# A change to a kernel

A Trainium2 kernel in raw Bass. Each change is traced through the code before it is run; then its result is given, and at the end why.

## The inputs

From the reference program:

~~~python
kernel_name = 'mk_conv_preact_d1_conv_nchw256_61aab5'
_drawn_inputs = setup_inputs
def setup_inputs(seed: int = 0):
    np.random.seed(seed)
    _w = jnp.asarray
    def _rec_inputs():
        import jax
        import jax.numpy as jnp
        _gk = jax.random.key(seed)
        x = -0.0002928 + 1 * jax.random.normal(jax.random.fold_in(_gk, 1), (4, 256, 64, 64), jnp.float32)
        return x
    x = _rec_inputs()
    def _L0_conv_setup():
        import jax, jax.numpy as jnp
        import numpy as np
        B, C, H, W = (4, 256, 64, 64)
        CQ = C // 4
        key = jax.random.key(seed)
        k1, k2, k3, k4, k5 = jax.random.split(key, 5)
        x = jax.random.normal(k1, (B, C, H, W), dtype=jnp.float32)
        Wq = jax.random.normal(k2, (CQ, C), dtype=jnp.float32) * (1.0 / np.sqrt(C))
        Wk = jax.random.normal(k3, (CQ, C), dtype=jnp.float32) * (1.0 / np.sqrt(C))
        Wv = jax.random.normal(k4, (C, C), dtype=jnp.float32) * (1.0 / np.sqrt(C))
        gamma = jax.random.normal(k5, (1,), dtype=jnp.float32)
        return {'x': x, 'Wq': Wq, 'Wk': Wk, 'Wv': Wv, 'gamma': gamma}
    _L0_conv_all = _L0_conv_setup()
    _L0_conv_in = {k: v for k, v in _L0_conv_all.items() if k in ('Wq', 'Wk', 'Wv', 'gamma', )}
    del _L0_conv_all
    return {
        "x": x,
        "L0_conv_Wq": _L0_conv_in["Wq"],
        "L0_conv_Wk": _L0_conv_in["Wk"],
        "L0_conv_Wv": _L0_conv_in["Wv"],
        "L0_conv_gamma": _L0_conv_in["gamma"],
    }
def setup_inputs(seed=0):
    import zlib
    import numpy as np
    out = dict(_drawn_inputs(seed))
    spreads = {}
    factors = {}
    for name, (base, spread) in spreads.items():
        noise = np.random.default_rng([zlib.crc32(name.encode()), seed]).standard_normal(out[name].shape)
        drawn = base * np.exp(spread * noise) if base else spread * noise
        out[name] = jnp.asarray(drawn.astype(out[name].dtype))
    for name, factor in factors.items():
        out[name] = (out[name] * factor).astype(out[name].dtype)
    return out
~~~

## The kernel

This version passes the check below. Parts that the changes do not touch are left out, as marked.

~~~python
import concourse.bass as bass
from concourse import mybir
from contextlib import ExitStack
def groupnorm_attention(nc, x, wqT, wkT, wvT, gamma, out):
    f32, f16, i32 = mybir.dt.float32, mybir.dt.float16, mybir.dt.int32
    ALU, ACT, AX = mybir.AluOpType, mybir.ActivationFunctionType, mybir.AxisListType
    BATCH, C, N = x.shape
    P = 128
    H = C // P
    CQ = wqT.shape[1]
    CH = 512
    NCH = N // CH
    T = N // P
    NPC = 4
    PC = N // NPC
    MT = CH // P
    GRP = 4
    RING = 2 * GRP
    VW = C + 2 + C
    VL0 = C + 2
    GN = 8
    NG = 32 // GN
    PROJ = NCH + T
# ... lines 24 to 31 stand in the diff
    xv = x.rearrange("b (h p) n -> b p h n", p=P)
    ov = out.rearrange("b (h p) n -> b p h n", p=P)
    with ExitStack() as ctx:
        def sb(name, shape, dt):
            return ctx.enter_context(nc.sbuf_tensor(name, shape, dt))
# ... lines 37 to 46 stand in the diff
        wqk = sb("wqk", [P, H, P], f32)
        wv = sb("wv", [P, H, C], f32)
        wqkh = sb("wqkh", [P, H, P], f16)
        wqkl = sb("wqkl", [P, H, P], f16)
        wvh = sb("wvh", [P, H, C], f16)
# ... lines 52 to 70 stand in the diff
        cm = sb("cm", [P, 32], f32)
        cv = sb("cv", [P, 32], f32)
        tm = sb("tm", [P, NG, GN], f32)
        tv = sb("tv", [P, NG, GN], f32)
        gmean = sb("gmean", [P, NG], f32)
        gvar = sb("gvar", [P, NG], f32)
        gr = sb("gr", [P, NG], f32)
        gt = sb("gt", [P, NG], f32)
        bm = sb("bm", [P, NG, GN], f32)
        br = sb("br", [P, NG, GN], f32)
        nmean = sb("nmean", [P, 32], f32)
        nrstd = sb("nrstd", [P, 32], f32)
        rscale = sb("rscale", [P, H], f32)
        rbias = sb("rbias", [P, H], f32)
        O = ctx.enter_context(nc.psum_tensor("O", [P, MT, 512], f32))
        S = ctx.enter_context(nc.psum_tensor("S", [P, 2, 512], f32))
        ST = ctx.enter_context(nc.psum_tensor("ST", [P, 2, 512], f32))
# ... lines 88 to 94 stand in the diff
        w_split = sem("w_split")
        w_hi = sem("w_hi")
        xin_read = sem("xin_read")
        res_coefs = sem("res_coefs")
        coef_step = sem("coef_step")
        coefs_ready = sem("coefs_ready")
        x0_normal = sem("x0_normal")
        xn_ready = sem("xn_ready")
        xh_ready = sem("xh_ready")
        xl_ready = [sem("xl_ready0"), sem("xl_ready1")]
        xl_turn = sem("xl_turn")
# ... lines 106 to 117 stand in the diff
        o_ready = sem("o_ready")
        rden_ready = sem("rden_ready")
        osb_ready = sem("osb_ready")
        ot_ready = sem("ot_ready")
        res_ready = sem("res_ready")
        out_ready = sem("out_ready")
        block = ctx.enter_context(nc.Block())
        ds = bass.ds
        @block.sync
        def _(sp):
            for q in range(4):
                sp.dma_start(x0[:, :, q * N // 4:(q + 1) * N // 4],
                             xv[0, :, :, q * N // 4:(q + 1) * N // 4]).then_inc(x0_in[q], 16)
            sp.dma_start(wqk[:, :, 0:CQ], wqT.rearrange("(h p) q -> p h q", p=P)).then_inc(w_in, 16)
            sp.dma_start(wqk[:, :, CQ:P], wkT.rearrange("(h p) q -> p h q", p=P)).then_inc(w_in, 16)
            sp.dma_start(wv[:, :, :], wvT.rearrange("(h p) v -> p h v", p=P)).then_inc(w_in, 16)
            sp.dma_start(gam[:, :], gamma).then_inc(w_in, 16)
            with sp.Fori(0, BATCH) as b:
# ... lines 136 to 156 stand in the diff
                        sp.dma_start(ov[b, :, :, ds(j * CH, CH)], RES[:, :, :]).then_inc(out_stored, 16)
# ... lines 158 to 197 stand in the diff
                mm(O[:, i, 0:C + 1], ph, V[:, ds(t * VW, C + 1)], start=first, stop=False)
# ... lines 199 to 259 stand in the diff
                    pe.wait_ge(osb_ready, c * MT + i + 1)
# ... lines 261 to 268 stand in the diff
                    for k in range(MT):
                        i = MT * r + k
                        n = ds(i * CH, CH)
                        for h in range(H):
                            pe.wait_ge(xl_ready[h], b * NPC + 2 * r + k // 2 + 1)
                        pe.wait_ge(proj_bank_free, b * PROJ + i + 1)
                        for h in range(H):
                            mm(O[:, k, :], wqkh[:, h, :], XH[:, h, n], start=h == 0, stop=False)
                            mm(O[:, k, :], wqkl[:, h, :], XH[:, h, n], start=False, stop=False)
                            m = mm(O[:, k, :], wqkh[:, h, :], XL[:, h, n], start=False, stop=h == H - 1)
                        m.then_inc(proj_ready, 1)
                def values(i, k, lag):
                    pe.wait_ge(proj_bank_free, b * PROJ + NCH + i + MT - lag + 1)
                    for h in range(H):
                        xh, xl = XH[:, h, ds(i * P, P)], XL[:, h, ds(i * P, P)]
                        mm(O[:, k, 0:C], xh, wvh[:, h, :], start=h == 0, stop=False)
                        mm(O[:, k, 0:C], xh, wvl[:, h, :], start=False, stop=False)
                        m = mm(O[:, k, 0:C], xl, wvh[:, h, :], start=False, stop=h == H - 1)
                    m.then_inc(proj_ready, 1)
                for half in range(2):
                    with pe.Fori(half * NCH // 2, (half + 1) * NCH // 2) as r:
                        for k in range(MT):
# ... lines 291 to 354 stand in the diff
            for q in range(NPC):
                act.wait_ge(x0_normal, q + 1)
                for h in range(H):
                    nc.scalar.copy(XH[:, h, q * PC:(q + 1) * PC], x0[:, h, q * PC:(q + 1) * PC]).then_inc(xh_ready, 1)
            with act.Fori(0, BATCH) as b:
                def round_values(i, k):
                    act.wait_ge(proj_ready, b * PROJ + NCH + i + 1)
                    nc.scalar.copy(V[:, ds(i * VW, C)], O[:, k, 0:C]).then_inc(proj_hi, 1)
                with act.Fori(0, NCH // MT) as r:
                    for k in range(MT):
                        i = MT * r + k
                        n = ds(i * CH, CH)
                        act.wait_ge(proj_ready, b * PROJ + i + 1)
# ... lines 368 to 384 stand in the diff
                    chunk(b, j, True, True)
                chunk(b, NCH - 1, False, True)
        @block.vector
        def _(dve):
            ve = nc.vector
            def stepper(n, before):
                done = [before]
                def step(ins):
                    done[0] += 1
                    ins.then_inc(coef_step, 1)
                    dve.wait_ge(coef_step, n * COEF + done[0])
                return step, done
            def group_variances(n):
                step, done = stepper(n, 0)
                for h in range(H):
                    last = ve.bn_aggr(mv[:, h, :], stats[:, h, :, :].rearrange("p a b -> p (a b)"))
                step(last)
                ve.tensor_copy(cm[:, 0:H], mv[:, :, 0])
                step(ve.tensor_copy(cv[:, 0:H], mv[:, :, 1]))
                flat = "p a b -> p (a b)"
                ve.transpose(tm[:, :, :].rearrange(flat), cm[:, :])
                step(ve.transpose(tv[:, :, :].rearrange(flat), cv[:, :]))
                step(ve.tensor_reduce(gmean[:, :], tm[:, :, :], axis=AX.X, op=ALU.add))
                step(ve.tensor_scalar(gmean[:, :], gmean[:, :], 1.0 / GN, None, ALU.mult))
                spread = gmean[:, :].unsqueeze(2).to_broadcast([P, NG, GN])
                ve.tensor_copy(bm[:, :, :], spread)
                step(ve.tensor_tensor(tm[:, :, :], tm[:, :, :], spread, ALU.subtract))
                step(ve.tensor_tensor(tm[:, :, :], tm[:, :, :], tm[:, :, :], ALU.mult))
                step(ve.tensor_tensor(tv[:, :, :], tv[:, :, :], tm[:, :, :], ALU.add))
                step(ve.tensor_reduce(gvar[:, :], tv[:, :, :], axis=AX.X, op=ALU.add))
                step(ve.tensor_scalar(gvar[:, :], gvar[:, :], 1.0 / GN, EPS, ALU.mult, ALU.add))
                assert done[0] == COEF_VAR
            def inverse_roots(n):
# ... lines 418 to 420 left out
                                      ALU.logical_shift_right))
                step(ve.tensor_scalar(gr[:, :].bitcast(i32), gt[:, :].bitcast(i32), -1.0, float(RSQRT_GUESS),
                                      ALU.mult, ALU.add))
                for _ in range(3):
                    step(ve.scalar_tensor_tensor(gt[:, :], gr[:, :], -0.5, gr[:, :], ALU.mult, ALU.mult))
                    step(ve.tensor_tensor(gt[:, :], gt[:, :], gvar[:, :], ALU.mult))
                    step(ve.scalar_tensor_tensor(gr[:, :], gt[:, :], 1.5, gr[:, :], ALU.add, ALU.mult))
                ve.transpose(nmean[:, :], bm[:, :, :].rearrange(flat))
                step(ve.tensor_copy(br[:, :, :], gr[:, :].unsqueeze(2).to_broadcast([P, NG, GN])))
                assert done[0] == COEF
# ... lines 431 to 493 stand in the diff
                    dve.wait_ge(rden_ready, c * MT + i + 1)
# ... lines 495 to 511 stand in the diff
            ve.memset(rden[:, 3:4], 0.0).then_inc(out_ready, 2)
            for q in range(NPC):
                dve.wait_ge(x0_in[q], 16)
                for a in range(q * PC // CH, (q + 1) * PC // CH):
                    for h in range(H):
                        last = ve.bn_stats(stats[:, h, a, :], x0[:, h, a * CH:(a + 1) * CH])
            last.then_inc(xin_read, 1)
            dve.wait_ge(xin_read, 2)
            group_variances(0)
            inverse_roots(0)
            dve.wait_ge(coefs_ready, 1)
            for q in range(NPC + 1):
                if q < NPC:
                    for h in range(H):
                        last = normalise(x0[:, h, q * PC:(q + 1) * PC], x0[:, h, q * PC:(q + 1) * PC], h)
                    last.then_inc(x0_normal, 1)
                if q > 0:
                    dve.wait_ge(xh_ready, 2 * q)
                    cols = slice((q - 1) * PC, q * PC)
                    ve.tensor_tensor(XL[:, 0, cols], x0[:, 0, cols], XH[:, 0, cols],
                                     ALU.subtract).then_inc(xl_ready[0], 1)
                if q == 0:
                    dve.wait_ge(w_hi, 1)
                    ve.tensor_tensor(wqkl[:, :, :], wqk[:, :, :], wqkh[:, :, :], ALU.subtract).then_inc(w_split, 1)
                    ve.tensor_tensor(wvl[:, :, :], wv[:, :, :], wvh[:, :, :], ALU.subtract).then_inc(w_split, 1)
            with dve.Fori(0, BATCH) as b:
                def split_values(i, k):
                    dve.wait_ge(proj_hi, b * PROJ + NCH + i + 1)
                    ve.tensor_tensor(V[:, ds(i * VW + VL0, C)], O[:, k, 0:C], V[:, ds(i * VW, C)],
                                     ALU.subtract).then_inc(proj_bank_free, 1)
                with dve.Fori(0, NCH // MT) as r:
                    for k in range(MT):
# ... lines 544 to 565 stand in the diff
                                        ALU.mult, ALU.mult).then_inc(res_coefs, 1)
                with dve.Fori(0, NPC) as j:
                    chunk(b, j, True, False)
                chunk(b, NPC, True, True, coefs=True)
                with dve.Fori(NPC + 1, NCH - 1) as j:
                    chunk(b, j, True, True)
                chunk(b, NCH - 1, False, True)
def kernel(**inputs):
    import numpy as np
# ... lines 575 to 592 left out
~~~

## The check

Each version is built for the chip and then run in the instruction-level simulator with its race detector on. The run must end, and the outputs must be finite and agree with the reference within bounds. A version can fail by a data race, a semaphore race, a deadlock, NaN or inf, wrong values, a read of memory that it has not written, or a refusal by the build. The simulator fills memory that was never written with NaN and refuses most reads of bytes that still belong to an earlier tile.

## Change 1, to the kernel above

~~~diff
--- before.py
+++ after.py
@@ -24,8 +24,8 @@
     VR = 3
     EPS = 1e-5
     SHIFT = 8.0
-    ROWM = 64.0
     RSQRT_GUESS = 0x5F3759DF
+    DSUB = 2
     COEF = 22
     COEF_VAR = 10
     assert 2 * CQ == P and C == H * P and T == 32 and NCH == 8 and T == VR * NCH + 8
@@ -37,10 +37,8 @@
         def sem(name):
             return ctx.enter_context(nc.semaphore(name))
         F1 = sb("F1", [P, N], f16)
-        F2 = sb("F2", [P, N], f16)
         G1 = sb("G1", [P, N], f16)
-        G2 = sb("G2", [P, N], f16)
-        FL = sb("FL", [CQ, N], f16)
+        FGL = sb("FGL", [P, N], f16)
         V = sb("V", [P, T * VW], f16)
         XH = sb("XH", [P, H, N], f16)
         XL = sb("XL", [P, H, N], f16)
@@ -52,19 +50,19 @@
         wvl = sb("wvl", [P, H, C], f16)
         gam = sb("gam", [P, 1], f32)
         ident = sb("ident", [P, P], f32)
-        ident16 = sb("ident16", [P, P], f16)
-        PF = sb("PF", [P, RING, CH], f32)
+        ones = sb("ones", [P, P], f32)
+        SC = sb("SC", [P, T * CH], f32)
         PH = sb("PH", [P, RING, CH], f16)
         PL = sb("PL", [P, RING, CH], f16)
         OSB = sb("OSB", [P, MT, C], f32)
         RES = sb("RES", [P, H, CH], f32)
-        x0 = sb("x0", [P, H, N], f32)
+        x0 = SC[:, 0:H * N].rearrange("p (h n) -> p h n", h=H)
         xin = sb("xin", [P, H, PC], f32)
         xin_res = sb("xin_res", [P, H, CH], f32)
-        XNF = sb("XNF", [P, H, PC], f32)
-        mx = sb("mx", [P, MT, NCH], f32)
+        MX = sb("MX", [P, CH], f32)
         mxc = sb("mxc", [P, MT], f32)
-        mpair = sb("mpair", [P, MT, 2], f16)
+        diag = sb("diag", [P, MT, P], f32)
+        MB = sb("MB", [P, CH], f32)
         rden = sb("rden", [P, MT], f32)
         stats = sb("stats", [P, H, NCH, 6], f32)
         mv = sb("mv", [P, H, 2], f32)
@@ -88,7 +86,9 @@
         w_in = sem("w_in")
         x0_in = [sem(f"x0_in{i}") for i in range(4)]
         xin_in = sem("xin_in")
+        load_turn = sem("load_turn")
         res_in = sem("res_in")
+        fl_moved = [sem("fl_moved0"), sem("fl_moved1")]
         fg_moved = [sem("fg_moved0"), sem("fg_moved1")]
         out_stored = sem("out_stored")
         consts = sem("consts")
@@ -106,12 +106,18 @@
         proj_ready = sem("proj_ready")
         proj_hi = sem("proj_hi")
         proj_bank_free = sem("proj_bank_free")
-        st_ready = sem("st_ready")
-        st_bank_free = sem("st_bank_free")
-        max_step = sem("max_step")
-        mpair_ready = sem("mpair_ready")
-        mrow_psum = sem("mrow_psum")
-        mrow_ready = sem("mrow_ready")
+        store_turn = sem("store_turn")
+        s_stored = sem("s_stored")
+        s_maxed = sem("s_maxed")
+        maxt_ready = sem("maxt_ready")
+        mxc_ready = sem("mxc_ready")
+        diag_ready = sem("diag_ready")
+        mb_psum = sem("mb_psum")
+        mb_ready = sem("mb_ready")
+        sub_turn = sem("sub_turn")
+        sub_first = sem("sub_first")
+        sub_ready = sem("sub_ready")
+        weighed = sem("weighed")
         s_ready = sem("s_ready")
         exp_done = sem("exp_done")
         pl_ready = sem("pl_ready")
@@ -136,21 +142,19 @@
                 for half in range(2):
                     sp.wait_ge(proj_bank_free, b * PROJ + 4 + 4 * (half + 1))
                     cols = slice(half * N // 2, (half + 1) * N // 2)
-                    sp.dma_start(F1[CQ:P, cols], FL[:, cols]).then_inc(fg_moved[half], 16)
-                    sp.dma_start(F2[CQ:P, cols], F1[0:CQ, cols]).then_inc(fg_moved[half], 16)
+                    sp.dma_start(F1[CQ:P, cols], FGL[0:CQ, cols]).then_inc(fl_moved[half], 16)
                     sp.dma_start(G1[0:CQ, cols], G1[CQ:P, cols]).then_inc(fg_moved[half], 16)
+                    sp.wait_ge(fl_moved[half], 16 * (b + 1))
+                    sp.dma_start(FGL[0:CQ, cols], FGL[CQ:P, cols]).then_inc(fg_moved[half], 16)
                 after = sp.snap((b + 1) % BATCH)
                 for norm in range(2):
                     with sp.Fori(norm * NPC, (norm + 1) * NPC) as j:
                         c = b * NCH + j
                         sp.wait_ge(res_ready, 2 * c + 1)
                         sp.dma_start(xin_res[:, :, :], xv[b, :, :, ds(j * CH, CH)]).then_inc(res_in, 16)
-                        if norm:
-                            sp.wait_ge(xin_read, b * NPC + NPC + 2)
-                            sp.wait_ge(xn_ready, b * NPC + j - NPC + 1)
-                        else:
-                            sp.wait_ge(xn_ready, b * NPC + 1)
-                            sp.wait_ge(xin_read, b * NPC + j + 2)
+                        sp.wait_ge(xin_read, b * NPC + (NPC if norm else j) + 2)
+                        sp.sem_inc(load_turn, 1)
+                        sp.wait_ge(xl_ready[1], b * NPC + (j if norm else NPC))
                         sp.dma_start(xin[:, :, :],
                                      xv[after, :, :, ds((j - norm * NPC) * PC, PC)]).then_inc(xin_in, 16)
                         sp.wait_ge(out_ready, 2 * c + 4)
@@ -158,40 +162,43 @@
             sp.wait_ge(out_stored, 16 * BATCH * NCH + 1)
         @block.gpsimd
         def _(pool):
-            pool.memset(F2[0:CQ, :], 0.0).then_inc(consts, 1)
-            pool.memset(G2[0:CQ, :], 0.0).then_inc(consts, 1)
             pool.memset(V[:, :].rearrange("p (t w) -> p t w", w=VW)[:, :, C:C + 1], 1.0).then_inc(consts, 1)
+            pool.memset(ones[:, :], 1.0).then_inc(consts, 1)
             pool.memset(ident[:, :], 0.0).then_inc(consts, 1)
-            pool.memset(ident16[:, :], 0.0).then_inc(consts, 1)
-            pool.wait_ge(consts, 5)
-            pool.memset(F2[0:2, :], 1.0).then_inc(consts, 1)
-            pool.wait_ge(consts, 6)
-            pool.memset(F2[0:1, :], ROWM).then_inc(consts, 1)
-            for m in (ident, ident16):
-                pool.affine_select(out=m[:, :], in_=m[:, :], compare_op=ALU.not_equal, fill=1.0,
-                                   base=0, pattern=[[-1, P]], channel_multiplier=1).then_inc(consts, 1)
+            pool.wait_ge(consts, 3)
+            pool.affine_select(out=ident[:, :], in_=ident[:, :], compare_op=ALU.not_equal, fill=1.0,
+                               base=0, pattern=[[-1, P]], channel_multiplier=1).then_inc(consts, 1)
             for q in range(NPC):
                 pool.wait_ge(xh_ready, 2 * q + 2)
                 cols = slice(q * PC, (q + 1) * PC)
                 pool.tensor_tensor(XL[:, 1, cols], x0[:, 1, cols], XH[:, 1, cols], ALU.subtract).then_inc(xl_ready[1], 1)
-            with pool.Fori(1, BATCH + 1) as b:
-                with pool.Fori(0, NPC) as j:
-                    for h in range(H):
-                        pool.wait_ge(xh_ready, 2 * (b * NPC + j) + h + 1)
-                        pool.sem_inc(xl_turn, 1)
-                        cols = ds(j * PC, PC)
-                        pool.tensor_tensor(XL[:, h, cols], XNF[:, h, :], XH[:, h, cols],
-                                           ALU.subtract).then_inc(xl_ready[h], 1)
+            def low_input(b, piece):
+                for h in range(H):
+                    pool.wait_ge(xh_ready, 2 * (NPC * (b + 1) + piece) + h + 1)
+                    pool.sem_inc(xl_turn, 1)
+                    cols = ds(piece * PC, PC)
+                    pool.tensor_tensor(XL[:, h, cols], xin[:, h, :], XH[:, h, cols],
+                                       ALU.subtract).then_inc(xl_ready[h], 1)
+            def subtract_maxima(c):
+                pool.wait_ge(mb_ready, c + 1)
+                pool.sem_inc(sub_turn, 1)
+                for t in range(DSUB, T):
+                    tile = SC[:, t * CH:(t + 1) * CH]
+                    pool.tensor_tensor(tile, tile, MB[:, :], ALU.subtract).then_inc(sub_ready, 1)
+            with pool.Fori(0, BATCH) as b:
+                with pool.Fori(0, NPC + 1) as j:
+                    subtract_maxima(b * NCH + j)
+                with pool.Fori(NPC + 1, NCH) as j:
+                    subtract_maxima(b * NCH + j)
+                    low_input(b, j - NPC - 1)
+                low_input(b, NPC - 1)
         @block.tensor
         def _(pe):
             mm = nc.tensor.matmul
-            def transposed_scores(j, i, q, sigma, bank):
-                pe.wait_ge(st_bank_free, sigma + 1)
-                mm(ST[:, bank, :], G1[:, ds(j * CH + i * P, P)], F1[:, ds(q * CH, CH)],
-                   start=True, stop=True).then_inc(st_ready, 1)
-            def scores(j, t, bank):
+            def scores(j, c, t, bank):
+                pe.wait_ge(s_stored, c * T + t + 1)
                 mm(S[:, bank, :], F1[:, ds(t * P, P)], G1[:, ds(j * CH, CH)], start=True, stop=False)
-                mm(S[:, bank, :], F2[:, ds(t * P, P)], G2[:, ds(j * CH, CH)],
+                mm(S[:, bank, :], F1[0:CQ, ds(t * P, P)], FGL[0:CQ, ds(j * CH, CH)],
                    start=False, stop=True).then_inc(s_ready, 1)
             def weigh(t, slot, i, first=False, last=False):
                 ph = PH[:, slot, i * P:(i + 1) * P]
@@ -199,61 +206,69 @@
                 mm(O[:, i, 0:C], ph, V[:, ds(t * VW + VL0, C)], start=False, stop=False)
                 return mm(O[:, i, 0:C + 1], PL[:, slot, i * P:(i + 1) * P], V[:, ds(t * VW, C + 1)],
                           start=False, stop=last)
-            def maxima_to_rows(c):
-                pe.wait_ge(mpair_ready, c + 1)
+            def transpose_maxima(c, outputs):
+                pe.wait_ge(out_ready, 2 * outputs + 2)
+                pe.wait_ge(s_maxed, c * T + T)
                 for i in range(MT):
-                    m = mm(ST[0:2, 0, i * P:(i + 1) * P], mpair[:, i, :], ident16[:, :], start=True, stop=True)
-                m.then_inc(mrow_psum, 1)
-            def group(j, c, g, half, first=False, st=0):
+                    m = nc.tensor.transpose(ST[:, 0, i * P:(i + 1) * P], MX[:, i * P:(i + 1) * P], ident[:, :])
+                m.then_inc(maxt_ready, 1)
+            def spread_maxima(c):
+                pe.wait_ge(diag_ready, c + 1)
+                mm(ST[:, 1, :], ones[:, :], diag[:, :, :].rearrange("p i n -> p (i n)"),
+                   start=True, stop=True).then_inc(mb_psum, 1)
+            def group(j, c, g, half, ahead, first=False):
                 for k in range(GRP):
                     t = GRP * g + k
-                    tau = c * T + t
-                    pe.wait_ge(exp_done, tau + GRP - 1)
-                    scores(j, t + GRP, k % 2)
-                    pe.wait_ge(pl_ready, tau + 1)
+                    for n, (s, bank) in enumerate(ahead[k]):
+                        if n == 0:
+                            scores(j + 1, c + 1, s, bank)
+                    pe.wait_ge(pl_ready, c * T + t + 1)
                     for i in range(MT):
                         if not (first and k == 0 and i == 0):
-                            weigh(t, half * GRP + k, i, first=first and k == 0)
-                        if first and st and k == 0 and i % 2:
-                            pe.wait_ge(out_ready, 2 * c + 1 + i // 2)
-                        if st == 2 and i % 2:
-                            w = 2 * k + i // 2
-                            transposed_scores(j + 1, w % MT, 2 * g + w // MT,
-                                              (c + 1) * T + 2 * t + i // 2, i // 2)
-                        if st == 1 and i == 1:
-                            transposed_scores(j + 1, k, g + 2, (c + 1) * T + RING + t, k % 2)
+                            w = weigh(t, half * GRP + k, i, first=first and k == 0)
+                        if i == 1:
+                            for s, bank in ahead[k][1:]:
+                                scores(j + 1, c + 1, s, bank)
+                    w.then_inc(weighed, 1)
             def first_weights(c):
                 pe.wait_ge(pl_ready, c * T + 1)
                 weigh(0, 0, 0, first=True)
             def chunk(b, j, more):
                 c = b * NCH + j
-                group(j, c, 0, 0, first=True, st=2 * more)
-                group(j, c, 1, 1, st=2 * more)
+                none = [[]] * GRP
+                group(j, c, 0, 0, [[(k, k % 2)] for k in range(GRP)] if more else none, first=True)
+                group(j, c, 1, 1, [[(GRP + 2 * k, 0), (GRP + 2 * k + 1, 1)] for k in range(GRP)] if more else none)
                 with pe.Fori(1, T // RING - 1) as p:
-                    group(j, c, 2 * p, 0, st=1 * more)
-                    group(j, c, 2 * p + 1, 1, st=1 * more)
+                    for half in range(2):
+                        g = 2 * p + half
+                        group(j, c, g, half, [[(GRP * g + GRP + k, k % 2)] for k in range(GRP)] if more else none)
                 for k in range(GRP):
                     t = T - RING + k
-                    if more and k == 2:
-                        maxima_to_rows(c + 1)
-                    pe.wait_ge(exp_done, c * T + t + GRP - 1)
-                    scores(j, t + GRP, k % 2)
+                    if more and k < 3:
+                        scores(j + 1, c + 1, T - GRP + (0, 1, 3)[k], (0, 1, 1)[k])
+                    if more and k == 3:
+                        transpose_maxima(c + 1, c)
                     pe.wait_ge(pl_ready, c * T + t + 1)
                     for i in range(MT):
-                        weigh(t, k, i)
+                        w = weigh(t, k, i)
+                        if more and k == 1 and i == 1:
+                            scores(j + 1, c + 1, T - GRP + 2, 0)
+                    w.then_inc(weighed, 1)
                 for i in range(MT):
                     for k in range(GRP):
                         t = T - GRP + k
                         if i == 0:
                             pe.wait_ge(pl_ready, c * T + t + 1)
                         w = weigh(t, GRP + k, i, last=k == GRP - 1)
+                        if i == MT - 1 and k < GRP - 1:
+                            w.then_inc(weighed, 1)
                     w.then_inc(o_ready, 1)
-                    if more:
-                        if i == 0:
-                            pe.wait_ge(mrow_ready, c + 2)
-                        pe.wait_ge(exp_done, c * T + T + i - 1)
-                        scores(j + 1, i, i % 2)
-                pe.wait_ge(out_ready, 2 * c + 2)
+                    if more and i == 0:
+                        spread_maxima(c + 1)
+                if more:
+                    pe.wait_ge(mb_ready, c + 2)
+                else:
+                    pe.wait_ge(out_ready, 2 * c + 2)
                 for i in range(MT):
                     if more and i == MT - 1:
                         first_weights(c + 1)
@@ -261,8 +276,10 @@
                     for h in range(H):
                         m = nc.tensor.transpose(ST[:, h, i * P:(i + 1) * P], OSB[:, i, h * P:(h + 1) * P],
                                                 ident[:, :])
+                        if (i, h) == (0, 0):
+                            m.then_inc(weighed, 1)
                 m.then_inc(ot_ready, 1)
-            pe.wait_ge(consts, 9)
+            pe.wait_ge(consts, 4)
             pe.wait_ge(w_split, 2)
             with pe.Fori(0, BATCH) as b:
                 with pe.Fori(0, NCH // MT) as r:
@@ -291,64 +308,86 @@
                             if k < VR:
                                 values(VR * r + k, k, VR)
                             if k == 0:
-                                pe.wait_ge(out_ready, 2 * NCH * b + 2)
-                                pe.wait_ge(fg_moved[half], 48 * (b + 1))
-                            transposed_scores(0, k, r, b * NCH * T + MT * r + k, k % 2)
+                                pe.wait_ge(fg_moved[half], 32 * (b + 1))
+                            scores(0, b * NCH, MT * r + k, k % 2)
                 for i in range(4):
-                    values(VR * NCH + i, i, VR)
-                maxima_to_rows(b * NCH)
-                for k in range(GRP):
-                    if k % 2 == 0:
-                        values(VR * NCH + 4 + k, k, MT)
-                        values(VR * NCH + 5 + k, k + 1, MT)
-                    if k == 0:
-                        pe.wait_ge(mrow_ready, b * NCH + 1)
-                    if k >= 2:
-                        pe.wait_ge(exp_done, b * NCH * T + k - 1)
-                    if k == GRP - 1:
-                        pe.wait_ge(proj_bank_free, (b + 1) * PROJ + MT)
-                    scores(0, k, k % 2)
+                    values(VR * NCH + i, i, VR if i < VR else MT)
+                transpose_maxima(b * NCH, b * NCH)
+                values(VR * NCH + 4, 0, MT)
+                values(VR * NCH + 5, 1, MT)
+                spread_maxima(b * NCH)
+                values(VR * NCH + 6, 2, MT)
+                values(VR * NCH + 7, 3, MT)
+                pe.wait_ge(proj_bank_free, (b + 1) * PROJ + MT)
                 first_weights(b * NCH)
                 with pe.Fori(0, NCH - 1) as j:
                     chunk(b, j, True)
                 chunk(b, NCH - 1, False)
         @block.scalar
         def _(act):
-            def exps(c, g, half, k):
-                act.wait_ge(s_ready, c * T + GRP * g + k + 1)
-                slot = half * GRP + k
-                nc.scalar.activation(PH[:, slot, :], S[:, k % 2, :], ACT.Exp, bias=SHIFT)
-                nc.scalar.activation(PF[:, slot, :], S[:, k % 2, :], ACT.Exp, bias=SHIFT).then_inc(exp_done, 1)
+            def exps(c, t, slot):
+                act.wait_ge(weighed, c * T + t + 1)
+                tile = SC[:, ds(t * CH, CH)]
+                nc.scalar.activation(PH[:, slot, :], tile, ACT.Exp, bias=SHIFT)
+                nc.scalar.activation(tile, tile, ACT.Exp, bias=SHIFT).then_inc(exp_done, 1)
+            def store(c, t, bank, used=True):
+                if used:
+                    act.wait_ge(pl_ready, (c - 1) * T + t + 1)
+                act.wait_ge(s_ready, c * T + t + 1)
+                act.sem_inc(store_turn, 1)
+                nc.scalar.activation(SC[:, ds(t * CH, CH)], S[:, bank, :], ACT.Copy).then_inc(s_stored, 1)
+            def later_exps(c, t, slot):
+                act.wait_ge(sub_ready, (T - DSUB) * c + t - DSUB + 2)
+                exps(c, t, slot)
+            def copy_maxima(c):
+                act.wait_ge(sub_ready, (T - DSUB) * c + 1)
+                act.wait_ge(mb_psum, c + 1)
+                nc.scalar.copy(MB[:, :], ST[:, 1, :]).then_inc(mb_ready, 1)
+            def first_exps(c, t):
+                if t < DSUB:
+                    act.wait_ge(sub_first, DSUB * c + t + 1)
+                    exps(c, t, t)
+                else:
+                    later_exps(c, t, t)
             def chunk(b, j, more, norm):
                 c = b * NCH + j
                 for k in range(GRP):
-                    exps(c, 1, 1, k)
+                    later_exps(c, GRP + k, GRP + k)
+                    if more:
+                        store(c + 1, k, k % 2)
+                for k in range(GRP):
+                    later_exps(c, RING + k, k)
+                    if more:
+                        store(c + 1, GRP + 2 * k, 0)
+                    if k == GRP - 1:
+                        later_exps(c, RING + GRP, GRP)
+                    if more:
+                        store(c + 1, GRP + 2 * k + 1, 1)
                 with act.Fori(1, T // RING - 1) as p:
-                    for k in range(GRP):
-                        exps(c, 2 * p, 0, k)
-                    for k in range(GRP):
-                        exps(c, 2 * p + 1, 1, k)
-                for k in range(GRP):
-                    exps(c, NCH - 2, 0, k)
-                for k in range(GRP):
-                    exps(c, NCH - 1, 1, k)
+                    for k in range(RING):
+                        later_exps(c, RING * p + GRP + 1 + k, (GRP + 1 + k) % RING)
+                        if more:
+                            store(c + 1, RING * p + GRP + k, k % 2)
+                for k in range(GRP):
+                    if k < GRP - 1:
+                        later_exps(c, T - GRP + 1 + k, GRP + 1 + k)
+                    if more:
+                        store(c + 1, T - GRP + k, k % 2)
+                act.wait_ge(res_coefs, b + 1)
+                act.wait_ge(res_in, 16 * (c + 1))
+                act.wait_ge(out_stored, 16 * c + 1)
+                for h in range(H):
+                    nc.scalar.activation(RES[:, h, :], xin_res[:, h, :], ACT.Identity,
+                                         scale=rscale[:, h:h + 1], bias=rbias[:, h:h + 1]).then_inc(res_ready, 1)
                 if more:
-                    act.wait_ge(mrow_psum, c + 2)
-                    nc.scalar.copy(G2[0:2, ds((j + 1) * CH, CH)], ST[0:2, 0, :]).then_inc(mrow_ready, 1)
-                for k in range(GRP):
-                    if k < 2:
-                        if k == 0:
-                            act.wait_ge(res_coefs, b + 1)
-                            act.wait_ge(res_in, 16 * (c + 1))
-                            act.wait_ge(out_stored, 16 * c + 1)
-                        nc.scalar.activation(RES[:, k, :], xin_res[:, k, :], ACT.Identity,
-                                             scale=rscale[:, k:k + 1], bias=rbias[:, k:k + 1]).then_inc(res_ready, 1)
-                    elif norm:
+                    copy_maxima(c + 1)
+                for k in range(GRP):
+                    if norm and k >= 2:
                         if k == 2:
                             act.wait_ge(xn_ready, b * NPC + j - NPC + 2)
-                        nc.scalar.copy(XH[:, k - 2, ds((j - NPC) * PC, PC)], XNF[:, k - 2, :]).then_inc(xh_ready, 1)
-                    if more:
-                        exps(c + 1, 0, 0, k)
+                        nc.scalar.copy(XH[:, k - 2, ds((j - NPC) * PC, PC)], xin[:, k - 2, :]).then_inc(xh_ready, 1)
+                    if more:
+                        first_exps(c + 1, k)
             act.wait_ge(w_in, 64)
             nc.scalar.copy(wqkh[:, :, :], wqk[:, :, :])
             nc.scalar.copy(wvh[:, :, :], wv[:, :, :]).then_inc(w_hi, 1)
@@ -368,17 +407,20 @@
                         nc.scalar.copy(F1[0:CQ, n], O[0:CQ, k, :])
                         nc.scalar.copy(G1[CQ:P, n], O[CQ:P, k, :]).then_inc(proj_hi, 1)
                 with act.Fori(0, NCH) as r:
-                    for k in range(VR):
-                        round_values(VR * r + k, k)
+                    for k in range(MT):
+                        if k < VR:
+                            round_values(VR * r + k, k)
+                        store(b * NCH, MT * r + k, k % 2, used=False)
                 for i in range(4):
                     round_values(VR * NCH + i, i)
-                act.wait_ge(mrow_psum, b * NCH + 1)
-                nc.scalar.copy(G2[0:2, 0:CH], ST[0:2, 0, :]).then_inc(mrow_ready, 1)
-                for k in range(GRP):
-                    if k % 2 == 0:
-                        round_values(VR * NCH + 4 + k, k)
-                        round_values(VR * NCH + 5 + k, k + 1)
-                    exps(b * NCH, 0, 0, k)
+                round_values(VR * NCH + 4, 0)
+                round_values(VR * NCH + 5, 1)
+                copy_maxima(b * NCH)
+                round_values(VR * NCH + 6, 2)
+                first_exps(b * NCH, 0)
+                round_values(VR * NCH + 7, 3)
+                for k in range(1, GRP):
+                    first_exps(b * NCH, k)
                 with act.Fori(0, NPC) as j:
                     chunk(b, j, True, False)
                 with act.Fori(NPC, NCH - 1) as j:
@@ -431,63 +473,78 @@
                 ve.transpose(nrstd[:, :], br[:, :, :].rearrange(flat)).then_inc(coefs_ready, 1)
             def normalise(dst, src, h):
                 return ve.tensor_scalar(dst, src, nmean[:, h:h + 1], nrstd[:, h:h + 1], ALU.subtract, ALU.mult)
-            def maxima(i, q, sigma, bank):
-                dve.wait_ge(st_ready, sigma + 1)
-                ve.tensor_reduce(mx[:, i, ds(q, 1)], ST[:, bank, :], axis=AX.X, op=ALU.max).then_inc(st_bank_free, 1)
-            def max_pair(c):
-                dve.wait_ge(st_bank_free, 2 + (c + 1) * T)
-                ve.tensor_reduce(mxc[:, :], mx[:, :, :], axis=AX.X, op=ALU.max).then_inc(max_step, 1)
-                dve.wait_ge(max_step, 2 * c + 1)
-                ve.tensor_scalar(mpair[:, :, 0], mxc[:, :], -1.0 / ROWM, None, ALU.mult).then_inc(max_step, 1)
-                dve.wait_ge(max_step, 2 * c + 2)
-                ve.scalar_tensor_tensor(mpair[:, :, 1], mpair[:, :, 0], -ROWM, mxc[:, :],
-                                        ALU.mult, ALU.subtract).then_inc(mpair_ready, 1)
-            def low_part(c, g, half, k):
-                dve.wait_ge(exp_done, c * T + GRP * g + k + 1)
-                slot = half * GRP + k
-                ve.tensor_tensor(PL[:, slot, :], PF[:, slot, :], PH[:, slot, :], ALU.subtract).then_inc(pl_ready, 1)
+            def maximum(c, t, first=False):
+                dve.wait_ge(s_stored, c * T + t + 3)
+                tile = SC[:, ds(t * CH, CH)]
+                if first:
+                    ve.tensor_copy(MX[:, :], tile).then_inc(s_maxed, 1)
+                else:
+                    dve.wait_ge(s_maxed, c * T + t)
+                    ve.tensor_tensor(MX[:, :], tile, MX[:, :], ALU.max).then_inc(s_maxed, 1)
+            def max_diagonals(c):
+                dve.wait_ge(maxt_ready, c + 1)
+                ve.tensor_reduce(mxc[:, :], ST[:, 0, :].rearrange("p (i n) -> p i n", n=P), axis=AX.X,
+                                 op=ALU.max).then_inc(mxc_ready, 1)
+                dve.wait_ge(mxc_ready, c + 1)
+                ve.tensor_tensor(diag[:, :, :], ident[:, :].unsqueeze(1).to_broadcast([P, MT, P]),
+                                 mxc[:, :].unsqueeze(2).to_broadcast([P, MT, P]),
+                                 ALU.mult).then_inc(diag_ready, 1)
+            def subtract_first(c):
+                dve.wait_ge(mb_ready, c + 1)
+                for t in range(DSUB):
+                    tile = SC[:, t * CH:(t + 1) * CH]
+                    ve.tensor_tensor(tile, tile, MB[:, :], ALU.subtract).then_inc(sub_first, 1)
+            def low_part(c, t, slot):
+                dve.wait_ge(exp_done, c * T + t + 1)
+                ve.tensor_tensor(PL[:, slot, :], SC[:, ds(t * CH, CH)], PH[:, slot, :],
+                                 ALU.subtract).then_inc(pl_ready, 1)
+            def piece_statistics(j, a):
+                for h in range(H):
+                    last = ve.bn_stats(stats[:, h, ds(2 * j + a, 1), :], xin[:, h, a * CH:(a + 1) * CH])
+                return last
             def chunk(b, j, more, norm, coefs=False):
                 c = b * NCH + j
-                for g in range(2):
-                    for k in range(GRP):
-                        w = 2 * (GRP * g + k)
+                for k in range(GRP):
+                    low_part(c, GRP + k, GRP + k)
+                    if more:
+                        maximum(c + 1, k, first=k == 0)
+                if coefs:
+                    group_variances(b + 1)
+                for k in range(GRP):
+                    low_part(c, RING + k, k)
+                    if more:
+                        maximum(c + 1, GRP + 2 * k)
+                    if k == GRP - 1:
+                        low_part(c, RING + GRP, GRP)
+                    if more:
+                        maximum(c + 1, GRP + 2 * k + 1)
+                with dve.Fori(1, T // RING - 1) as p:
+                    for k in range(RING):
+                        low_part(c, RING * p + GRP + 1 + k, (GRP + 1 + k) % RING)
                         if more:
-                            maxima(w % MT, w // MT, (c + 1) * T + w, 0)
-                        low_part(c, g + 1, (g + 1) % 2, k)
-                        if more:
-                            maxima(w % MT + 1, w // MT, (c + 1) * T + w + 1, 1)
-                with dve.Fori(1, T // RING - 1) as p:
-                    for half in range(2):
-                        g = 2 * p + half
-                        for k in range(GRP):
-                            if more:
-                                maxima(k, g + 2, (c + 1) * T + RING + GRP * g + k, k % 2)
-                            low_part(c, g + 1, 1 - half, k)
+                            maximum(c + 1, RING * p + GRP + k)
+                if not norm:
+                    dve.wait_ge(xin_in, 16 * (c + 1))
+                    piece_statistics(j, 0)
+                for k in range(GRP):
+                    if k < GRP - 1:
+                        low_part(c, T - GRP + 1 + k, GRP + 1 + k)
+                    if more:
+                        maximum(c + 1, T - GRP + k)
                 if more:
-                    max_pair(c + 1)
-                n = NPC * (b + 1) + j - NPC
-                for k in range(GRP):
-                    if coefs and k == 0:
-                        dve.wait_ge(xin_read, NPC * b + 2 + NPC)
-                    if coefs and k == 1:
-                        group_variances(b + 1)
-                    if coefs and k == GRP - 1:
+                    max_diagonals(c + 1)
+                if norm:
+                    if coefs:
                         inverse_roots(b + 1)
-                    low_part(c, NCH - 1, 1, k)
-                    if k == (GRP - 1 if norm else 0):
-                        dve.wait_ge(xin_in, 16 * (c + 1))
-                    if k in (0, GRP - 1) and not norm:
-                        a = k // (GRP - 1)
-                        for h in range(H):
-                            last = ve.bn_stats(stats[:, h, ds(2 * j + a, 1), :], xin[:, h, a * CH:(a + 1) * CH])
-                        if a == 1:
-                            last.then_inc(xin_read, 1)
-                    if k == GRP - 1 and norm:
-                        dve.wait_ge(coefs_ready, b + 2)
-                        dve.wait_ge(xl_ready[1], n)
-                        for h in range(H):
-                            last = normalise(XNF[:, h, :], xin[:, h, :], h)
-                        last.then_inc(xn_ready, 1)
+                    dve.wait_ge(coefs_ready, b + 2)
+                    dve.wait_ge(xin_in, 16 * (c + 1))
+                    for h in range(H):
+                        last = normalise(xin[:, h, :], xin[:, h, :], h)
+                    last.then_inc(xn_ready, 1)
+                else:
+                    piece_statistics(j, 1).then_inc(xin_read, 1)
+                if more:
+                    subtract_first(c + 1)
                 for i in range(MT):
                     dve.wait_ge(o_ready, c * MT + i + 1)
                     ve.reciprocal(rden[:, i:i + 1], O[:, i, C:C + 1]).then_inc(rden_ready, 1)
@@ -495,17 +552,18 @@
                     ve.tensor_scalar(OSB[:, i, :], O[:, i, 0:C], rden[:, i:i + 1], gam[:, :],
                                      ALU.mult, ALU.mult).then_inc(osb_ready, 1)
                     if more and i < MT - 1:
-                        low_part(c + 1, 0, 0, i)
+                        low_part(c + 1, i, i)
                 dve.wait_ge(res_ready, 2 * c + 3)
                 dve.wait_ge(ot_ready, c + 1)
                 for h in range(H):
                     ve.tensor_tensor(RES[:, h, :], ST[:, h, :], RES[:, h, :], ALU.add).then_inc(out_ready, 1)
                 if more:
-                    low_part(c + 1, 0, 0, MT - 1)
-            ve.memset(cm[:, :], 0.0).then_inc(st_bank_free, 1)
-            ve.memset(cv[:, :], 1.0).then_inc(st_bank_free, 1)
-            for k in range(MT):
-                ve.memset(mpair[:, k, :], 0.0).then_inc(proj_bank_free, 1)
+                    low_part(c + 1, MT - 1, MT - 1)
+            ve.memset(cm[:, :], 0.0).then_inc(s_stored, 2)
+            ve.memset(cv[:, :], 1.0)
+            ve.memset(mxc[:, 0:1], 0.0).then_inc(proj_bank_free, MT)
+            ve.memset(mxc[:, 1:2], 0.0).then_inc(weighed, RING)
+            ve.memset(mxc[:, 2:3], 0.0).then_inc(sub_ready, 1)
             ve.memset(gmean[:, :], 0.0).then_inc(xn_ready, 1)
             for k, credited in enumerate((xin_read, res_ready, out_stored)):
                 ve.memset(rden[:, k:k + 1], 0.0).then_inc(credited, 1)
@@ -544,22 +602,27 @@
                         i = MT * r + k
                         n = ds(i * CH, CH)
                         dve.wait_ge(proj_hi, b * PROJ + i + 1)
-                        ve.tensor_tensor(FL[:, n], O[0:CQ, k, :], F1[0:CQ, n], ALU.subtract)
-                        ve.tensor_tensor(G2[CQ:P, n], O[CQ:P, k, :], G1[CQ:P, n],
+                        ve.tensor_tensor(FGL[0:CQ, n], O[0:CQ, k, :], F1[0:CQ, n], ALU.subtract)
+                        ve.tensor_tensor(FGL[CQ:P, n], O[CQ:P, k, :], G1[CQ:P, n],
                                          ALU.subtract).then_inc(proj_bank_free, 1)
-                with dve.Fori(0, NCH) as r:
+                def first_maxima(r, first):
                     for k in range(MT):
-                        maxima(k, r, b * NCH * T + MT * r + k, k % 2)
                         if k < VR:
                             split_values(VR * r + k, k)
-                max_pair(b * NCH)
+                        maximum(b * NCH, MT * r + k, first=first and k == 0)
+                first_maxima(0, True)
+                with dve.Fori(1, NCH) as r:
+                    first_maxima(r, False)
+                max_diagonals(b * NCH)
                 for i in range(4):
                     split_values(VR * NCH + i, i)
-                for k in range(GRP):
-                    if k % 2 == 0:
-                        split_values(VR * NCH + 4 + k, k)
-                        split_values(VR * NCH + 5 + k, k + 1)
-                    low_part(b * NCH, 0, 0, k)
+                split_values(VR * NCH + 4, 0)
+                split_values(VR * NCH + 5, 1)
+                subtract_first(b * NCH)
+                split_values(VR * NCH + 6, 2)
+                split_values(VR * NCH + 7, 3)
+                for k in range(GRP):
+                    low_part(b * NCH, k, k)
                 dve.wait_ge(coefs_ready, b + 1)
                 ve.tensor_scalar(rscale[:, :], nrstd[:, 0:H], 1.0, None, ALU.add)
                 ve.scalar_tensor_tensor(rbias[:, :], nmean[:, 0:H], -1.0, nrstd[:, 0:H],
~~~

### Trace

1. The diff in order.
- Constants: ROWM goes, DSUB = 2 comes.
- SBUF: F2, G2, FL, ident16, PF, XNF, mx and mpair go. FGL, ones, SC, MX, diag and MB come. x0 becomes a view of `SC[:, 0:H * N]`.
- Semaphores: the st_, max_step, mpair and mrow names go. load_turn, fl_moved, s_stored, s_maxed, maxt/mxc/diag_ready, mb_*, sub_*, store_turn and weighed come.
- SP: the F/G moves, and the guards of the `xin` reload.
- Pool: constants, `low_input` from `xin`, `subtract_maxima` on SC tiles 2..31.
- PE: K = 64 second score matmul, scores of c+1 during chunk c, `transpose_maxima`, `spread_maxima`, `weighed`.
- ACT: `store` PSUM to SC, in-place exponentials, `copy_maxima`.
- DVE: `maximum`, `max_diagonals`, `subtract_first`, in-place normalise, starting credits, moved statistics.

2. Space. Removed per partition, mx and mpair aside: 8+8+8+0.25+16+32+8 = 80.25 KiB. Added: 8+0.5+64+2+2+2 = 78.5 KiB. Net use falls. About nine more semaphores fit.

3. F/G operands. DVE writes F low to `FGL[0:CQ]` and G low to `FGL[CQ:P]`. SP moves F low to `F1[CQ:P]`, waits `fl_moved >= 16(b+1)`, then copies G low over `FGL[0:CQ]`. So F1 = [Fhi; Flo], G1 = [Ghi; Ghi], and the second matmul adds Fhi·Glo. Can PE run before the F1 move lands? `fg_moved >= 32(b+1)` needs both counted DMAs in full, one of which was issued after the fl_moved wait. Closed; the Trainium skill's DMA page asks for exactly the full completion count.

4. S banks. Credit is 2. `scores` waits `s_stored >= cT+t+1`: t=0 needs 1 (credit), t=2 needs 3 (store 0), t=31 needs 32 (store 29). Banks follow t's parity, also in the irregular tail: 28→0, 29→1, 30→0, 31→1. `maximum` waits cT+t+3, which is store t itself. The DVE credit cannot be confused with ACT increments, since store 0 needs a score that needed the credit.

5. Does `store` overwrite live SC data? For b=0 the x0 view lies under tiles 0..15. Readers of x0 are DVE and Pool (XL) and ACT (XH). PE's projections wait for all four pieces of both `xl_ready`, and scores come after them on PE, so s_ready orders the stores. For later chunks `pl_ready >= (c-1)T+t+1` shows low_part has read tile t. At a new batch PE has waited on every pl_ready. Closed.

6. PH/PL slots. `weighed` has credit 8; `exps` waits cT+t+1, meaning tile t-8 was weighed. Per chunk: 24 from six groups, 4 from tiles 24..27, 3 at i=3, and one on the first OSB transpose, which makes 32. Tile 31's increment sits on a later PE instruction; matmuls complete in program order by the Trainium skill's TensorE page, so it covers.

7. Subtraction counts. sub_ready has credit 1 and 30 per chunk. Tile t waits 30c+t: tile 2 gives 30c+2 = 1+30c+1, tile 31 gives 30c+31. `copy_maxima(c)` waits 30c+1, all of Pool's earlier MB reads; DVE's MB reads are covered because ACT already waited both sub_first counts. Pool's in-place writes follow mb_ready, hence maxt_ready, hence s_maxed: every maximum was read first.

8. ST banks. `transpose_maxima(c+1, c)` waits out_ready 2c+2, credit 2 plus outputs to c-1, so DVE has finished ST. `spread_maxima` writes bank 1 after diag_ready, past DVE's read of bank 0. OSB transposes wait mb_ready c+2, past ACT's read of bank 1. No bank collision appears. MX is rewritten only after DVE saw maxt_ready; diag likewise.

9. Deadlock in the chunk tail? PE at k=3 waits for maximum 31. That needs store 31, so score 31 (issued at k=2) and pl_ready of tile 31; exp 31 needs tile 23 weighed, long done. DVE and ACT alternate 29/28, 30/29, 31/30, then 31. Then DVE max_diagonals, PE spread at i=0, ACT copy, Pool and DVE subtract, first_exps needing tiles 24..27 weighed. It advances. In the opening loops, store(4+2k) meets scores 4+2k issued before the matching weighing, and exp 12 needs tile 4. In the middle, exp 8p+5+k needs tile 8p-3+k, already weighed. No cycle.

10. Batch prologue. PE: values 24..27, maxima transposes, values 28 and 29, spread, values 30 and 31. DVE: diagonals, splits 24..29, subtract, splits 30 and 31. ACT: rounds 24..29, copy, round 30, exp 0, round 31, exps 1..3. values 28 needs split 24, after max_diagonals, whose transposes precede on PE. Values 27 uses bank 3 with lag 4, last held by projection 7. Closed.

11. xin, now normalised in place. The load at norm=1, j=5 waits `xl_ready[1] >= 4b+5`: Pool's subtraction of piece 0, after XH's copies on ACT. Norm=0, j=0 needs 4b+4, the previous batch's last piece. xin_read 4b+j+2 covers statistics. Pool does subtract_maxima(5) then low_input(0); ACT copies XH piece 0 in chunk 4 without needing anything from low_input. Piece 3 follows the loop. The pieces meet.

12. The removed `dve.wait_ge(xin_read, NPC*b+2+NPC)` before group_variances: is bn_aggr now reading statistics with no wait? The Trainium skill's VectorE page says same-engine read-after-write is not safe by queue order alone. Between chunk 3's last bn_stats and this bn_aggr, DVE waits `s_maxed` for `maximum(c+1, 1)` and exp_done that stems from sub_first. Those are completions of later DVE instructions; VectorE is strict FIFO, so the statistics have landed. Closed, narrowly.

13. Constants and legality. consts totals 4 and PE waits 4; DVE sees ident through maxt_ready. Pool touches only SBUF. The K=64 operands both start at partition 0. cm, cv and gmean are set before the xin_read wait. Numerically MB is the column maximum for each query, exp is at most e^8 in fp16, and the denominator uses the same shift.

14. No fault stands. The riskiest new access is the score store into x0's bytes and reused tiles, closed by `act.wait_ge(pl_ready, (c - 1) * T + t + 1)`, at a new batch by PE's pl_ready waits, and, for the first batch, by PE's xl_ready waits. The removed statistics wait is next. The forecast is a pass.

Verdict before the run: it passes the check (chance of passing: 83 in 100).

### Result

The version passed the check.

## Why change 1 passed

A near version deadlocked:

~~~text
DeadlockException: Deadlock detected!
simulate(): machine quiescent with 24 timeline(s) still parked — deadlock:
  core 0 I-1565: parked on SemWait { wait: SyncWait { sync_type: semaphore, id: 130, ant_name: Some("s_stored"), wait_mode: sem_ge_reg, wait_value: None, wait_reg: Some("PE_tmp_1562") }, receive_overhead_ns: 29 }
  core 0 I-184: parked on SemWait { wait: SyncWait { sync_type: semaphore, id: 149, ant_name: Some("out_ready"), wait_mode: sem_ge_reg, wait_value: None, wait_reg: Some("SP_tmp_181") }, receive_overhead_ns: 0 }
[cut]
~~~

From that version to this one:

~~~diff
--- before.py
+++ after.py
@@ -277,4 +277,6 @@
                         m = nc.tensor.transpose(ST[:, h, i * P:(i + 1) * P], OSB[:, i, h * P:(h + 1) * P],
                                                 ident[:, :])
+                        if (i, h) == (0, 0):
+                            m.then_inc(weighed, 1)
                 m.then_inc(ot_ready, 1)
             pe.wait_ge(consts, 4)
~~~

The version holds because `weighed` rises by exactly 32 per chunk, the stride in `act.wait_ge(weighed, c * T + t + 1)`. The credit is RING = 8. Six groups give 24, tail tiles 24 to 27 give 4, and `if i == MT - 1 and k < GRP - 1:` gives 3. The thirty-second is `if (i, h) == (0, 0): m.then_inc(weighed, 1)` on the first OSB transpose.

The near version lacks those two lines, so each chunk gives 31 and one of the eight credits is lost per chunk. After c chunks, exponential t needs t - 7 + c tiles of its own chunk weighed.

Recounted by hand, the first jam is at c = 4. Score 30 is issued while tile 25 is being weighed, with 25 weighed. It waits for store 28, which on ScalarE follows exponential 29, and that now needs 26.

The message fits. One instruction is parked on `s_stored` with `PE_tmp_1562`, and SP is parked on `out_ready`. It prints no wait value and its list is cut, so chunk 4 and score 30 are likely only. The rule, that every round must return what the stride consumes, comes from the code. Nothing was run on a chip.

The trace in hindsight. Step 6 decided it: it counted 24, 4, 3 and the one on the first OSB transpose to 32 against the stride in `exps`. Step 9 then used that count for the exponentials in the tail. The pass settles for the simulator the order doubts of steps 5, 11 and 12 (stores over x0's bytes, in-place `xin`, the dropped statistics wait) and the cycle searches of steps 9 and 10.

To carry over. When a change adds a credited semaphore whose wait uses a per-round stride, add up every increment of one round, the irregular tail included. A shortfall of one may surface only several rounds later, when too little of the initial credit is left; by the count above, here four of the eight were gone.
